# A change to a kernel

A Trainium2 kernel in Tile for eight cores. Each change is traced through the code before it is run; then its result is given, and at the end why.

## The inputs

From the reference program:

~~~python
kernel_name = 'mk_adj_resnorm_d2_adj_r2_9f2fad'
~~~

The reference program's inputs, by name, type and shape, before any split over the cores:

~~~text
x: bfloat16 [64, 128, 128]
adj: bfloat16 [64, 128, 128]
L0_gnn_W1: bfloat16 [128, 64]
L0_gnn_b1: bfloat16 [128]
L0_gnn_W2: bfloat16 [128, 128]
L0_gnn_b2: bfloat16 [128]
L0_gnn_Wa: bfloat16 [128, 128]
L0_gnn_Wd1: bfloat16 [128, 128]
L0_gnn_bd1: bfloat16 [128]
L0_gnn_Wd2: bfloat16 [128, 128]
L0_gnn_bd2: bfloat16 [128]
L1_gnn_weight: bfloat16 [128, 128]
L1_gnn_bias: bfloat16 [128]
~~~

## The kernel

This version passes the check below.

~~~python
import math
from contextlib import ExitStack
from concourse import mybir, bass
F32 = mybir.dt.float32
BF = mybir.dt.bfloat16
AF = mybir.ActivationFunctionType
OP = mybir.AluOpType
ET = mybir.EngineType
LN2 = math.log(2.0)
NB = 8
EPS = 1e-5
ORDER = [0, 1, 2, 3, 8, 4, 5, 6, 7]
POOL_S = {0, 1, 2, 3, 4, 5, 6}
ACT_EV = {1, 3, 5}
def input_shard_spec():
    ax = ("core_a", "core_b", "hbm")
    return {"x": (ax, None, None), "adj": (ax, None, None)}
def kernel(tc, ins, outs):
    nc = tc.nc
    out = outs[0]
    with ExitStack() as st:
        cst = st.enter_context(tc.sbuf_pool(name="cst", bufs=1))
        wk = st.enter_context(tc.sbuf_pool(name="wk", bufs=3))
        pbig = st.enter_context(tc.psum_pool(name="pbig", bufs=3))
        py = st.enter_context(tc.psum_pool(name="py", bufs=1))
        st.enter_context(tc.manual_schedule(engines={ET.PE, ET.Activation, ET.DVE, ET.Pool}))
        V, A, P, T = nc.vector, nc.scalar, nc.gpsimd, nc.tensor
        def big(dt=F32, n=1024):
            return pbig.tile([128, n], dt, name="big", tag="big")
        def bank(h, name, dt=F32):
            return py.tile([128, 512 if dt == F32 else 1024], dt, name=name, tag=f"y{h}")
        def con(shape, dt, name):
            return cst.tile(shape, dt, name=name)
        def vcopy(o, i):
            V.tensor_copy(out=o, in_=i)
        def acopy(o, i):
            A.activation(out=o, in_=i, func=AF.Copy)
        An = con([128, NB, 128], BF, "An")
        Xn = con([128, NB, 128], BF, "Xn")
        w1d = con([128, 128], BF, "w1d")
        w2n = con([128, 128], BF, "w2n")
        wan = con([128, 128], BF, "wan")
        wd1n = con([128, 128], BF, "wd1n")
        wd2n = con([128, 128], BF, "wd2n")
        WL = con([128, 128], BF, "WL")
        b1 = con([128, 1], BF, "b1")
        bd1 = con([128, 1], BF, "bd1")
        b2r = con([128, 128], BF, "b2r")
        bd2r = con([128, 128], BF, "bd2r")
        blr = con([128, 128], BF, "blr")
        S_, C_ = nc.sync.dma_start, nc.scalar.dma_start
        S_(out=An[:, 0:4, :], in_=ins["adj"][0:4].rearrange("b n m -> n b m"))
        C_(out=An[:, 4:8, :], in_=ins["adj"][4:8].rearrange("b n m -> n b m"))
        S_(out=w1d[:, 0:64], in_=ins["L0_gnn_W1"][:, :])
        C_(out=w2n[:], in_=ins["L0_gnn_W2"][:, :])
        S_(out=wan[:], in_=ins["L0_gnn_Wa"][:, :])
        C_(out=w1d[:, 64:128], in_=ins["L0_gnn_W1"][:, :])
        S_(out=Xn[:], in_=ins["x"][:, :, :].rearrange("b n m -> n b m"))
        C_(out=b2r[:], in_=ins["L0_gnn_b2"][:].partition_broadcast(128))
        S_(out=b1[:], in_=ins["L0_gnn_b1"][:].unsqueeze(1))
        S_(out=wd1n[:], in_=ins["L0_gnn_Wd1"][:, :])
        S_(out=wd2n[:], in_=ins["L0_gnn_Wd2"][:, :])
        S_(out=bd2r[:], in_=ins["L0_gnn_bd2"][:].partition_broadcast(128))
        S_(out=bd1[:], in_=ins["L0_gnn_bd1"][:].unsqueeze(1))
        S_(out=WL[:], in_=ins["L1_gnn_weight"][:, :])
        S_(out=blr[:], in_=ins["L1_gnn_bias"][:].partition_broadcast(128))
        A.preload_act_table(AF.Derivative_Erf)
        ones = con([128, 128], BF, "ones")
        P.memset(ones[:], 1.0)
        warm = bank(0, "warm")
        for _ in range(22):
            T.matmul(warm[:, 0:128], lhsT=ones[:], rhs=ones[:], start=True, stop=True)
        ident = con([128, 128], BF, "ident")
        P.affine_select(out=ident[:], in_=ones[:], compare_op=OP.is_equal, fill=0.0, base=0, pattern=[[-1, 128]], channel_multiplier=1)
        idd = con([128, 128, 2], BF, "idd")
        vcopy(idd[:], ident[:].unsqueeze(2).to_broadcast([128, 128, 2]))
        tri = con([128, 128], BF, "tri")
        P.affine_select(out=tri[:], in_=ones[:], compare_op=OP.is_gt, fill=0.0, base=0, pattern=[[1, 128]], channel_multiplier=-1)
        gi = con([128, 1], mybir.dt.int32, "gi")
        for h in range(2):
            P.iota(gi[64 * h:64 * h + 64, :], pattern=[[0, 1]], base=0, channel_multiplier=1)
        gb = con([128, 1], F32, "gb")
        V.tensor_scalar(out=gb[:], in0=gi[:], scalar1=-math.sqrt(0.5), scalar2=None, op0=OP.mult)
        gscale = math.sqrt(0.5) * 63.0 / 5.0
        iop = con([128, 2, 32], F32, "iop")
        P.memset(iop[:], -5.0)
        for h in range(2):
            P.iota(iop[:, h, 16 * h:16 * h + 16], pattern=[[1, 16]], base=1, channel_multiplier=0, allow_small_or_imprecise_dtypes=True)
        pid32 = con([128, 1], F32, "pid32")
        for h in range(4):
            P.iota(pid32[32 * h:32 * h + 32, :], pattern=[[0, 1]], base=0, channel_multiplier=1, allow_small_or_imprecise_dtypes=True)
        mhalf = con([128, NB], F32, "mhalf")
        P.memset(mhalf[:], -0.5)
        par = con([128, 2], F32, "par")
        V.tensor_scalar(out=par[:, 0:1], in0=pid32[:], scalar1=15.5, scalar2=None, op0=OP.is_lt)
        V.tensor_scalar(out=par[:, 1:2], in0=pid32[:], scalar1=15.5, scalar2=None, op0=OP.is_gt)
        NZ = con([128, NB, 128], BF, "NZ")
        AT2 = con([128, NB, 128, 2], BF, "AT2")
        A2d = con([128, NB, 128, 2], BF, "A2d")
        vals = con([128, NB + 1, 8], BF, "vals")
        vcmp = con([128, NB + 1, 8], BF, "vcmp")
        ov = con([128, NB], BF, "ov")
        k1 = con([128, NB], F32, "k1")
        Pm = con([128, NB, 32], BF, "Pm")
        WT = con([128, 5, 128], BF, "WT")
        W1T, W2T, WaT, Wd1T, Wd2T = (WT[:, k, :] for k in range(5))
        XT = con([128, NB, 128], BF, "XT")
        Wab = con([128, 128], BF, "Wab")
        b2c = con([128, 128], BF, "b2c")
        bd2c = con([128, 128], BF, "bd2c")
        rf = con([128, NB + 1, 128], BF, "rf")
        rb2 = con([128, NB, 128], BF, "rb2")
        G = {}
        def AT(b):
            return AT2[:, b, :, 0]
        def gauss_mm(grp):
            ep = big()
            for u, b in enumerate(grp):
                for q in range(4):
                    for hf in range(2):
                        lhs = vals[:, b, 4 * hf + q:4 * hf + q + 1].to_broadcast([128, 64])
                        T.matmul(ep[64 * hf:64 * hf + 64, 512 * u + 128 * q:512 * u + 128 * q + 128], lhsT=lhs, rhs=ident[:], start=True, stop=True)
            return ep
        def gauss_act(grp, ep):
            n = len(grp)
            g = con([128, 2, 512], BF, f"g{grp[0]}")
            A.activation(out=g[:, 0:n, :], in_=ep[:, 0:512 * n].rearrange("p (u n) -> p u n", u=n), func=AF.Derivative_Erf, bias=gb[:], scale=gscale)
            for u, b in enumerate(grp):
                G[b] = g[:, u, :]
        def gauss(grp):
            gauss_act(grp, gauss_mm(grp))
        def mkcmp(lo, hi):
            n = hi - lo
            eq = wk.tile([128, NB, 7], BF, name="eq")
            vcopy(vcmp[:, lo:hi, 0:1], vals[:, lo:hi, 0:1])
            V.tensor_tensor(out=eq[:, 0:n, :], in0=vals[:, lo:hi, 1:8], in1=vals[:, lo:hi, 0:7], op=OP.is_equal)
            V.scalar_tensor_tensor(out=vcmp[:, lo:hi, 1:8], in0=eq[:, 0:n, :], scalar=-1e30, in1=vals[:, lo:hi, 1:8], op0=OP.mult, op1=OP.add)
        Em, St, Ht, Mt = {}, {}, {}, {}
        def st_e(b):
            E = wk.tile([128, 4, 128, 2], BF, name="Em", bufs=5)
            src = AT2[:, b] if b < NB else Rc2[:]
            V.tensor_tensor(out=E[:], in0=src.unsqueeze(1).to_broadcast([128, 4, 128, 2]),
                            in1=vcmp[:, b, :].rearrange("p (a e) -> p a e", e=2).unsqueeze(2).to_broadcast([128, 4, 128, 2]), op=OP.is_equal)
            Em[b] = E
        def st_s(b):
            St[b] = []
            for e in range(1 if b < NB else 2):
                S = con([128, 4, 128, 2], BF, f"S{b}{e}")
                a2 = A2d[:, b] if b < NB else A2c[:, e]
                if b in POOL_S:
                    for sp in range(4):
                        P.tensor_tensor(out=S[:, sp], in0=Em[b][:, sp], in1=a2, op=OP.mult)
                else:
                    V.tensor_tensor(out=S[:], in0=Em[b][:], in1=a2.unsqueeze(1).to_broadcast([128, 4, 128, 2]), op=OP.mult)
                St[b].append(S)
        tvs = []
        for h in range(2):
            tp = big()
            for k in range(4):
                T.matmul(tp[:, 256 * k:256 * k + 256], lhsT=An[:, 4 * h + k, :], rhs=idd[:].rearrange("p a b -> p (a b)"), start=True, stop=True)
            tvs.append(tp[:].rearrange("p (b i e) -> p b i e", b=4, e=2))
        V.tensor_scalar(out=NZ[:], in0=An[:], scalar1=0.0, scalar2=None, op0=OP.not_equal)
        misc = bank(1, "misc")
        ct, cp, cp2, bp = misc[:, 0:128], misc[:, 128:256], misc[:, 256:384], misc[:, 384:512]
        for b in range(NB):
            T.matmul(ct[:, b:b + 1], lhsT=NZ[:, b, :], rhs=ones[:, 0:1], start=True, stop=True)
        wps = bank(0, "wps", BF)
        for k, src in enumerate((w1d, w2n, wan)):
            T.transpose(wps[:, 128 * k:128 * k + 128], src[:], ident[:])
        for k in range(4):
            V.max(out=vals[:, k, :], in_=tvs[0][:, k, :, 0])
        acopy(AT2[:, 0:4], tvs[0])
        e01 = gauss_mm([0, 1])
        V.tensor_scalar(out=ov[:], in0=ct[:, 0:NB], scalar1=8.5, scalar2=None, op0=OP.is_gt)
        T.matmul(ct[:, 8:16], lhsT=tri[:], rhs=ov[:], start=True, stop=True)
        for k in range(4):
            V.max(out=vals[:, 4 + k, :], in_=tvs[1][:, k, :, 0])
        acopy(AT2[:, 4:8], tvs[1])
        V.scalar_tensor_tensor(out=k1[:], in0=ct[:, 8:16], scalar=1.0, in1=ov[:], op0=OP.add, op1=OP.mult)
        gauss_act([0, 1], e01)
        gauss([2, 3])
        V.tensor_tensor(out=Pm[:].rearrange("p (a b) c -> p a b c", b=2), in0=iop[:].unsqueeze(1).to_broadcast([128, 4, 2, 32]),
                        in1=k1[:].rearrange("p (a b) -> p a b", b=2).unsqueeze(3).to_broadcast([128, 4, 2, 32]), op=OP.is_equal)
        for c in range(4):
            for e in range(2):
                T.matmul(cp[32 * c:32 * c + 32, :], lhsT=Pm[:, 2 * c + e, :], rhs=AT(2 * c + e), start=(e == 0), stop=(e == 1), skip_group_check=True)
        for b in range(NB):
            T.matmul(ct[:, 16 + b:17 + b], lhsT=AT(b), rhs=ones[:, 0:1], start=True, stop=True)
        mkcmp(0, NB)
        st_e(0)
        V.tensor_tensor(out=A2d[:, 0:2], in0=AT2[:, 0:2], in1=AT2[:, 0:2], op=OP.mult)
        st_s(0)
        vcopy(WT[:, 0:3, :], wps[:, 0:384].rearrange("p (b i) -> p b i", b=3))
        gauss([4, 5])
        xps = bank(0, "xps", BF)
        for b in range(NB):
            T.transpose(xps[:, 128 * b:128 * b + 128], Xn[:, b, :], ident[:])
        deg = con([128, NB], F32, "deg")
        nz = con([128, NB], F32, "nz")
        degs = con([128, NB], F32, "degs")
        dis = con([128, NB], F32, "dis")
        Ac = con([128, 128], BF, "Ac")
        v8 = con([128, 8], F32, "v8")
        Rc2 = con([128, 128, 2], BF, "Rc2")
        vcopy(Ac[:], cp)
        V.max(out=v8[:], in_=cp)
        V.tensor_scalar(out=deg[:], in0=ct[:, 16:16 + NB], scalar1=1.0, scalar2=None, op0=OP.add)
        acb = Ac[:].unsqueeze(2).to_broadcast([128, 128, 2])
        V.scalar_tensor_tensor(out=Rc2[:], in0=acb, scalar=v8[:, 7:8], in1=acb, op0=OP.is_lt, op1=OP.mult)
        V.tensor_scalar(out=nz[:], in0=deg[:], scalar1=0.0, scalar2=None, op0=OP.is_equal)
        V.max(out=vals[:, NB, :], in_=Rc2[:, :, 0])
        V.tensor_tensor(out=degs[:], in0=deg[:], in1=nz[:], op=OP.add)
        gauss([6, 7])
        st_e(1)
        mkcmp(NB, NB + 1)
        gauss([8])
        vcopy(XT[:], xps[:].rearrange("p (b i) -> p b i", b=NB))
        st_s(1)
        A.preload_act_table(AF.Softplus)
        b1f = con([128, 1], F32, "b1f")
        vcopy(b1f[:], b1[:])
        def st_h(b):
            g = G[b]
            hp = big()
            for hf in range(2):
                T.matmul(hp[:, 512 * hf:512 * hf + 512], lhsT=W1T[64 * hf:64 * hf + 64, :], rhs=g[64 * hf:64 * hf + 64, :], start=True, stop=True)
            h = wk.tile([128, 8, 128], BF, name="h")
            A.activation(out=h[:], in_=hp[:].rearrange("p (s n) -> p s n", s=8), func=AF.Softplus, bias=b1f[:], scale=math.sqrt(math.pi) / 2)
            Ht[b] = h
        rp = big()
        for b in range(NB):
            T.matmul(rp[:, 128 * b:128 * b + 128], lhsT=XT[:, b, :], rhs=WaT, start=True, stop=True)
        T.matmul(bp, lhsT=ones[:], rhs=W2T, start=True, stop=True)
        st_h(0)
        vcopy(rf[:, 0:NB, :], rp[:].rearrange("p (b i) -> p b i", b=NB))
        V.scalar_tensor_tensor(out=b2c[:], in0=bp, scalar=-LN2, in1=b2r[:], op0=OP.mult, op1=OP.add)
        V.tensor_tensor(out=A2d[:, 2:8], in0=AT2[:, 2:8], in1=AT2[:, 2:8], op=OP.mult)
        V.tensor_tensor(out=Wab[:], in0=WaT, in1=b2c[:], op=OP.mult)
        for c in range(4):
            for e in range(2):
                T.matmul(cp2[32 * c:32 * c + 32, :], lhsT=Pm[:, 2 * c + e, :], rhs=rf[:, 2 * c + e, :], start=(e == 0), stop=(e == 1), skip_group_check=True)
        st_e(2)
        st_s(2)
        rq = big()
        for b in range(NB):
            T.matmul(rq[:, 128 * b:128 * b + 128], lhsT=XT[:, b, :], rhs=Wab[:], start=True, stop=True)
        st_h(1)
        vcopy(rf[:, NB, :], cp2)
        vcopy(rb2[:], rq[:].rearrange("p (b i) -> p b i", b=NB))
        wq = bank(0, "wq", BF)
        for k, src in enumerate((wd1n, wd2n)):
            T.transpose(wq[:, 128 * k:128 * k + 128], src[:], ident[:])
        vcopy(WT[:, 3:5, :], wq[:, 0:256].rearrange("p (b i) -> p b i", b=2))
        bq = bank(1, "bq")
        T.matmul(bq[:, 0:128], lhsT=ones[:], rhs=Wd2T, start=True, stop=True)
        yT = []
        first = set()
        fen = con([1, 4], F32, "fen")
        A2c = con([128, 2, 128, 2], BF, "A2c")
        a2t = con([128, 128, 2], BF, "a2t")
        def ymm(b, lhsT, rhs):
            T.matmul(yT[b // 4][:, 128 * (b % 4):128 * (b % 4) + 128], lhsT=lhsT, rhs=rhs,
                     start=(b // 4) not in first, stop=True, skip_group_check=True)
            first.add(b // 4)
        def st_w(b):
            wp = big()
            for s in range(8):
                T.matmul(wp[:, 128 * s:128 * s + 128], lhsT=Ht[b][:, s, :], rhs=W2T, start=True, stop=True)
            m = wk.tile([128, 8, 128], BF, name="m")
            wv = wp[:].rearrange("p (s n) -> p s n", s=8)
            if b in ACT_EV:
                ws = wk.tile([128, 8, 128], BF, name="ws", bufs=2)
                acopy(ws[:], wv)
                wv = ws[:]
            V.tensor_tensor(out=m[:], in0=wv, in1=rf[:, b, :].unsqueeze(1).to_broadcast([128, 8, 128]), op=OP.mult)
            Mt[b] = m
        def st_y(b):
            m, Ss = Mt[b], St[b]
            if b < NB:
                ymm(b, rb2[:, b, :], A2d[:, b, :, 0])
                for s in range(8):
                    ymm(b, m[:, s, :], Ss[0][:, s // 2, :, s % 2])
            else:
                for c in (0, 2, 1, 3):
                    if c % 2:
                        vcopy(fen[:, c // 2:c // 2 + 1], yT[c // 2][0:1, 0:1])
                    sl = slice(32 * c, 32 * c + 32)
                    for e in range(2):
                        for s in range(8):
                            ymm(2 * c + e, m[sl, s, :], Ss[e][sl, s // 2, :, s % 2])
                for c in range(2):
                    vcopy(fen[:, 2 + c:3 + c], yT[c][0:1, 0:1])
        yS = con([128, NB, 128], BF, "yS")
        uS = con([128, NB, 128], BF, "uS")
        x1 = con([128, NB, 128], BF, "x1")
        ATn = con([128, NB, 128], BF, "ATn")
        Id = con([128, NB, 128], BF, "Id")
        tS = con([128, NB // 2, 2, 2, 64], BF, "tS")
        bd1f = con([128, 1], F32, "bd1f")
        def prep_d():
            P.tensor_tensor(out=dis[:], in0=degs[:], in1=mhalf[:], op=OP.pow)
            P.tensor_scalar(out=nz[:], in0=nz[:], scalar1=-1.0, scalar2=1.0, op0=OP.mult, op1=OP.add)
            P.tensor_tensor(out=dis[:], in0=dis[:], in1=nz[:], op=OP.mult)
        def prep_b(h):
            s4 = slice(4 * h, 4 * h + 4)
            ap_ = big()
            for k in range(4):
                o = ap_[:, 128 * k:128 * k + 128]
                T.matmul(o, lhsT=An[:, 4 * h + k, :], rhs=Id[:, 4 * h + k, :], start=(k == 0), stop=False, skip_group_check=True)
                T.matmul(o, lhsT=ident[:], rhs=Id[:, 4 * h + k, :], start=False, stop=True, skip_group_check=True)
            V.tensor_tensor(out=ATn[:, s4, :], in0=ap_[:, 0:512].rearrange("p (b i) -> p b i", b=4),
                            in1=dis[:, s4].unsqueeze(2).to_broadcast([128, 4, 128]), op=OP.mult)
        def ln_stats(src, n):
            st6 = wk.tile([128, 4, 6], F32, name="st6")
            mv = wk.tile([128, 4, 2], F32, name="mv")
            for k in range(n):
                V.bn_stats(out=st6[:, k, :], in_=src(k))
            for k in range(n):
                V.bn_aggr(out=mv[:, k, :], in_=st6[:, k, :])
            rs = wk.tile([128, 4], F32, name="rs")
            ve = wk.tile([128, 4], F32, name="ve")
            V.tensor_scalar(out=ve[:, 0:n], in0=mv[:, 0:n, 1], scalar1=EPS, scalar2=None, op0=OP.add)
            P.tensor_tensor(out=rs[:, 0:n], in0=ve[:, 0:n], in1=mhalf[:, 0:n], op=OP.pow)
            return mv, rs
        def ln_apply(src, dst, mv, rs, n, dve):
            if len(dve) < n:
                nm = wk.tile([128, 4], F32, name="nm")
                V.scalar_tensor_tensor(out=nm[:, 0:n], in0=mv[:, 0:n, 0], scalar=-1.0, in1=rs[:, 0:n], op0=OP.mult, op1=OP.mult)
            for k in range(n):
                if k in dve:
                    V.tensor_scalar(out=dst(k), in0=src(k), scalar1=mv[:, k, 0:1], scalar2=rs[:, k:k + 1], op0=OP.subtract, op1=OP.mult)
                else:
                    A.activation(out=dst(k), in_=src(k), func=AF.Identity, scale=rs[:, k:k + 1], bias=nm[:, k:k + 1])
        def node_group(lo, hi, mine, ps, dve1, dve2):
            n = hi - lo
            acopy(yS[:, lo:hi, :], yT[lo // 4][:, 128 * (lo % 4):128 * (lo % 4) + 128 * n].rearrange("p (b n) -> p b n", b=n))
            yield
            zp = ps()[:, 0:128 * n]
            T.matmul(zp, lhsT=Wd1T, rhs=yS[:, lo:hi, :], start=True, stop=True)
            A.activation(out=uS[:, lo:hi, :], in_=zp.rearrange("p (b n) -> p b n", b=n), func=AF.Softplus, bias=bd1f[:])
            yield
            wp = ps()[:, 0:128 * n]
            T.matmul(wp, lhsT=ident[:], rhs=Xn[:, lo:hi, :], start=True, stop=False, skip_group_check=True)
            T.matmul(wp, lhsT=ones[0:1, :], rhs=bd2c[0:1, :].unsqueeze(1).to_broadcast([1, n, 128]), start=False, stop=False, skip_group_check=True)
            for k in range(n):
                T.matmul(wp[:, 128 * k:128 * k + 128], lhsT=uS[:, lo + k, :], rhs=Wd2T, start=False, stop=True, skip_group_check=True)
            src = lambda k: wp[:, 128 * k:128 * k + 128]
            mv, rs = ln_stats(src, n)
            yield
            ln_apply(src, lambda k: x1[:, lo + k, :], mv, rs, n, dve1)
            yield
            tp = ps()[:, 0:128 * n]
            for k in range(n):
                T.matmul(tp[:, 128 * k:128 * k + 128], lhsT=x1[:, lo + k, :], rhs=ATn[:, lo + k, :], start=True, stop=True)
            for p in range(n // 2):
                acopy(tS[:, lo // 2 + p].rearrange("d k g i -> d g i k"), tp[:, 256 * p:256 * p + 256].rearrange("d (g i k) -> d g i k", g=2, k=2))
            yield
            op_ = ps()[:, 0:128 * n]
            opv = op_.rearrange("p (a k d) -> p a k d", k=2, d=128)
            T.matmul(op_, lhsT=ones[0:1, :], rhs=blr[0:1, :].unsqueeze(1).to_broadcast([1, n, 128]), start=True, stop=False, skip_group_check=True)
            x1v = x1[:, lo:hi, :].rearrange("p (a g) d -> p a g d", g=2)
            for k in range(2):
                for g in range(2):
                    T.matmul(opv[64 * g:64 * g + 64, :, k, :], lhsT=ident[:].rearrange("p (i k) -> p k i", k=2)[:, k, :], rhs=x1v[:, :, g, :],
                             start=False, stop=False, skip_group_check=True)
            for p in range(n // 2):
                for k in range(2):
                    T.matmul(opv[:, p, k, :], lhsT=tS[:, lo // 2 + p, k].rearrange("d g i -> d (g i)"), rhs=WL[:], start=False, stop=True, skip_group_check=True)
            src2 = lambda k: op_[:, 128 * k:128 * k + 128]
            mv, rs = ln_stats(src2, n)
            yield
            ln_apply(src2, lambda k: mine[:, k // 2, k % 2, :], mv, rs, n, dve2)
            yield
        groups = [(0, 4), (4, 6), (6, 8)]
        mines = [con([128, (hi - lo) // 2, 2, 128], BF, f"mine{lo}") for lo, hi in groups]
        evs = [con([128, 8, (hi - lo) // 2, 256], BF, f"every{lo}") for lo, hi in groups]
        orow = out[:, :, :].rearrange("(r a g) (i k) d -> a (g i) r (k d)", r=8, g=2, k=2)
        with tc.collective(replica_groups=[list(range(8))], shared_outs=[e[:] for e in evs], sems=3) as cc:
            def send(i):
                lo, hi = groups[i]
                inc = cc.remote_dma_broadcast_einops(evs[i][:].rearrange("p r a n -> p r (a n)"), mines[i][:].rearrange("p a k n -> p (a k n)"),
                                                     remote_sem=cc.sems[i], repeat="R p f -> S p R f")
                return inc
            def recv(i, inc):
                lo, hi = groups[i]
                cc.wait_inc(cc.sems[i], inc, acquire=[evs[i][:]])
                for a in range((hi - lo) // 2):
                    nc.sync.dma_start(out=orow[lo // 2 + a], in_=evs[i][:, :, a, :])
            V.tensor_tensor(out=a2t[:], in0=Rc2[:], in1=Rc2[:], op=OP.mult)
            st_e(3)
            st_s(3)
            V.scalar_tensor_tensor(out=bd2c[:], in0=bq[:, 0:128], scalar=-LN2, in1=bd2r[:], op0=OP.mult, op1=OP.add)
            for e in range(2):
                V.tensor_scalar(out=A2c[:, e], in0=a2t[:], scalar1=par[:, e:e + 1], scalar2=None, op0=OP.mult)
            vcopy(bd1f[:], bd1[:])
            yT.extend([bank(0, "yT0"), bank(1, "yT1")])
            gens = {}
            def step(g, k=1):
                for _ in range(k):
                    next(gens[g], None)
            prev = None
            for i, b in enumerate(ORDER):
                st_w(b)
                if prev is not None:
                    st_y(prev)
                if i + 2 < len(ORDER):
                    st_h(ORDER[i + 2])
                if i == 0:
                    st_e(8)
                    st_s(8)
                elif i == 1:
                    prep_d()
                    st_e(4)
                    st_s(4)
                    P.tensor_tensor(out=Id[:], in0=ident[:].unsqueeze(1).to_broadcast([128, NB, 128]),
                                    in1=dis[:].unsqueeze(2).to_broadcast([128, NB, 128]), op=OP.mult)
                elif i == 2:
                    st_e(5)
                    st_s(5)
                elif i == 3:
                    st_e(6)
                    st_s(6)
                elif i == 4:
                    st_e(7)
                    st_s(7)
                    prep_b(0)
                if prev == 8:
                    gens[0] = node_group(0, 4, mines[0], lambda: bank(0, "n0"), (), ())
                if 0 in gens:
                    step(0, 2)
                if i == 6:
                    prep_b(1)
                if prev == 5:
                    step(0, 9)
                    inc0 = send(0)
                    gens[1] = node_group(4, 6, mines[1], lambda: bank(0, "n1"), (1,), (1,))
                    step(1, 2)
                prev = b
            st_y(prev)
            step(1, 1)
            gens[2] = node_group(6, 8, mines[2], lambda: bank(1, "n2"), (1,), (1,))
            for _ in range(9):
                step(2)
                step(1)
            inc1 = send(1)
            inc2 = send(2)
            recv(0, inc0)
            recv(1, inc1)
            recv(2, inc2)
~~~

## The check

Each version is built for the chip and then run in the instruction-level simulator with its race detector on. The run must end, and the outputs must be finite and agree with the reference within bounds. A version can fail by a data race, a semaphore race, a deadlock, NaN or inf, wrong values, a read of memory that it has not written, or a refusal by the build. The simulator fills memory that was never written with NaN and refuses most reads of bytes that still belong to an earlier tile. Tile gives a tile its slot at its first write; tiles of one tag take their slots in the order in which the code first writes them, while other ready work may be reordered; a deadlock over slots is found when the kernel is built.

## Change 1, to the kernel above

~~~diff
--- before.py
+++ after.py
@@ -9,9 +9,9 @@
 LN2 = math.log(2.0)
 NB = 8
 EPS = 1e-5
-ORDER = [0, 1, 2, 3, 8, 4, 5, 6, 7]
-POOL_S = {0, 1, 2, 3, 4, 5, 6}
-ACT_EV = {1, 3, 5}
+ORDER = [0, 1, 8, 2, 3, 4, 5, 6, 7]
+POOL_S = {0, 1, 2, 3, 5, 6}
+ACT_EV = {1, 3, 5, 8, 7}
 def input_shard_spec():
     ax = ("core_a", "core_b", "hbm")
     return {"x": (ax, None, None), "adj": (ax, None, None)}
@@ -239,8 +239,6 @@
         for c in range(4):
             for e in range(2):
                 T.matmul(cp2[32 * c:32 * c + 32, :], lhsT=Pm[:, 2 * c + e, :], rhs=rf[:, 2 * c + e, :], start=(e == 0), stop=(e == 1), skip_group_check=True)
-        st_e(2)
-        st_s(2)
         rq = big()
         for b in range(NB):
             T.matmul(rq[:, 128 * b:128 * b + 128], lhsT=XT[:, b, :], rhs=Wab[:], start=True, stop=True)
@@ -386,64 +384,72 @@
                 cc.wait_inc(cc.sems[i], inc, acquire=[evs[i][:]])
                 for a in range((hi - lo) // 2):
                     nc.sync.dma_start(out=orow[lo // 2 + a], in_=evs[i][:, :, a, :])
-            V.tensor_tensor(out=a2t[:], in0=Rc2[:], in1=Rc2[:], op=OP.mult)
-            st_e(3)
-            st_s(3)
             V.scalar_tensor_tensor(out=bd2c[:], in0=bq[:, 0:128], scalar=-LN2, in1=bd2r[:], op0=OP.mult, op1=OP.add)
-            for e in range(2):
-                V.tensor_scalar(out=A2c[:, e], in0=a2t[:], scalar1=par[:, e:e + 1], scalar2=None, op0=OP.mult)
             vcopy(bd1f[:], bd1[:])
             yT.extend([bank(0, "yT0"), bank(1, "yT1")])
             gens = {}
-            def step(g, k=1):
-                for _ in range(k):
-                    next(gens[g], None)
+            NP = [lambda: bank(0, "n0"), lambda: bank(0, "n1"), lambda: bank(1, "n2")]
+            def emit_es(i):
+                if i == 0:
+                    st_e(2)
+                    st_s(2)
+                    V.tensor_tensor(out=a2t[:], in0=Rc2[:], in1=Rc2[:], op=OP.mult)
+                    for e in range(2):
+                        V.tensor_scalar(out=A2c[:, e], in0=a2t[:], scalar1=par[:, e:e + 1], scalar2=None, op0=OP.mult)
+                    st_e(8)
+                    st_s(8)
+                elif i == 1:
+                    st_e(3)
+                    st_s(3)
+                    prep_d()
+                elif i == 2:
+                    st_e(4)
+                    st_s(4)
+                    P.tensor_tensor(out=Id[:], in0=ident[:].unsqueeze(1).to_broadcast([128, NB, 128]),
+                                    in1=dis[:].unsqueeze(2).to_broadcast([128, NB, 128]), op=OP.mult)
+                elif i == 3:
+                    st_e(5)
+                    st_s(5)
+                elif i == 4:
+                    st_e(6)
+                    st_s(6)
+                    prep_b(0)
+                elif i == 5:
+                    st_e(7)
+                    st_s(7)
+                elif i == 6:
+                    prep_b(1)
+            live = []
+            incs = {}
+            def slot():
+                for g in list(live):
+                    if next(gens[g], "end") == "end":
+                        incs[g] = send(g)
+                        live.remove(g)
+            def launch(g):
+                lo, hi = groups[g]
+                gens[g] = node_group(lo, hi, mines[g], NP[g], (1,), (1,))
+                live.append(g)
             prev = None
-            for i, b in enumerate(ORDER):
-                st_w(b)
+            for i in range(len(ORDER) + 1):
+                b = ORDER[i] if i < len(ORDER) else None
+                if b is not None:
+                    st_w(b)
+                slot()
                 if prev is not None:
                     st_y(prev)
                 if i + 2 < len(ORDER):
                     st_h(ORDER[i + 2])
-                if i == 0:
-                    st_e(8)
-                    st_s(8)
-                elif i == 1:
-                    prep_d()
-                    st_e(4)
-                    st_s(4)
-                    P.tensor_tensor(out=Id[:], in0=ident[:].unsqueeze(1).to_broadcast([128, NB, 128]),
-                                    in1=dis[:].unsqueeze(2).to_broadcast([128, NB, 128]), op=OP.mult)
-                elif i == 2:
-                    st_e(5)
-                    st_s(5)
-                elif i == 3:
-                    st_e(6)
-                    st_s(6)
-                elif i == 4:
-                    st_e(7)
-                    st_s(7)
-                    prep_b(0)
-                if prev == 8:
-                    gens[0] = node_group(0, 4, mines[0], lambda: bank(0, "n0"), (), ())
-                if 0 in gens:
-                    step(0, 2)
-                if i == 6:
-                    prep_b(1)
+                emit_es(i)
+                if prev == 3:
+                    launch(0)
                 if prev == 5:
-                    step(0, 9)
-                    inc0 = send(0)
-                    gens[1] = node_group(4, 6, mines[1], lambda: bank(0, "n1"), (1,), (1,))
-                    step(1, 2)
+                    launch(1)
+                if prev == 7:
+                    launch(2)
+                slot()
                 prev = b
-            st_y(prev)
-            step(1, 1)
-            gens[2] = node_group(6, 8, mines[2], lambda: bank(1, "n2"), (1,), (1,))
-            for _ in range(9):
-                step(2)
-                step(1)
-            inc1 = send(1)
-            inc2 = send(2)
-            recv(0, inc0)
-            recv(1, inc1)
-            recv(2, inc2)
+            while live:
+                slot()
+            for g in range(len(groups)):
+                recv(g, incs[g])
~~~

### Trace

1. The diff, hunk by hunk.
   - Constants: `ORDER` becomes `[0, 1, 8, 2, 3, 4, 5, 6, 7]`. Block 4 leaves `POOL_S`, so `st_s(4)` moves to DVE. Blocks 7 and 8 join `ACT_EV`, which adds two `ws` tiles (tag `ws`, bufs=2).
   - `st_e(2)`/`st_s(2)` move from before `rq` into the main loop.
   - In the collective block, the `a2t`, `A2c` and `st_e(3)` work moves into `emit_es`. Node groups become generators in `live`, each stepped by `slot()` twice per trip.
   - `NP` gives groups 0 and 1 tag `y0` and group 2 tag `y1`, both with one slot. Group 0's apply splits change from `()` to `(1,)`. `recv` runs over `incs`.

2. `ORDER` and the accumulation banks. `ymm` uses `start=(b // 4) not in first`. With the new order, `st_y(0)` starts yT[0] and `st_y(8)` at c=2 starts yT[1]. The start flag clears written bits over the bank, and each later column set finds its bits clear and overwrites, as the Trainium skill describes for groups sharing a bank. Does block 8's bank start erase live sums? In yT[1] nothing came earlier, and yT[0] was started by block 0. The sums survive.

3. Row tiles in `st_y(8)`. Slices of 32 partitions make different row tiles write one bank. The c order 0, 2, 1, 3, with `vcopy(fen[...], yT[c // 2][0:1, 0:1])` before c=1 and c=3, puts a DVE read of the bank between them. Two closing `fen` copies follow before `st_y(2)`. The bytes they read in yT[1], column 0, are written at c=2 (b=4). These lines are intact in the new position.

4. Producers against first reads.
   - Block 8: at i=0 `emit_es` writes `a2t`, `A2c`, `Em[8]` and `S8`. `st_w(8)` is at i=2 and `st_y(8)` at i=3. `Ht[8]` comes from `st_h(ORDER[2])` at i=0, and `rf[:, NB, :]` is copied before the loop.
   - Block 2: `st_s(2)` at i=0, `st_h(2)` at i=1, `st_w(2)` at i=3, `st_y(2)` at i=4.
   - Block 7: `st_s(7)` at i=5, `st_y(7)` at i=9.
   - `prep_d` is at i=1, `Id` at i=2, `prep_b(0)` at i=4 and `prep_b(1)` at i=6. `ATn[:, 0:4]` is first read in group 0's fifth step.
   Each write precedes its read.

5. Rotating SBUF tags. `Em` has 5 slots and each is consumed by the `st_s` just after it. For `h` (3 slots), three are live at most: at i=0, Ht[0], Ht[1] and Ht[8]; `st_h(2)` at i=1 takes Ht[0]'s slot after `st_w(0)`. `m` has a current and a previous tile. `ws` is consumed inside its own `st_w`. Nothing is held too long.

6. Step timing of the generators. `node_group` has seven yields: (1) `yS` copy, (2) `zp` and Softplus, (3) `wp` and statistics, (4) first apply, (5) `tp` and `tS`, (6) `op_` and statistics, (7) second apply. The eighth `next` ends it. The values of prev are i=5: 3, i=6: 4, i=7: 5, i=8: 6, i=9: 7.
   - i=5: `launch(0)`, last `slot()`: g0 step 1.
   - i=6: g0 step 2, `st_y(4)`, g0 step 3.
   - i=7: g0 step 4, `st_y(5)`, `launch(1)`, then g0 step 5 and g1 step 1.
   - i=8: after `st_w(7)`, `slot()` gives g0 step 6, then g1 step 2. After `st_y(6)`, `slot()` gives g0 step 7, then g1 step 3.

7. Group 0 alone in tag `y0`. yT[0]'s last reader is step 1's `acopy`. `zp` is read by Softplus in step 2, before `wp` in step 3. `wp`'s last reads are in step 4, before `tp` in step 5. `tp` is read by the `tS` copies of step 5, before `op_` in step 6. Each tile is finished before the next is first written.

8. Both groups together at i=8. g0 step 6 writes `op_ = ps()[:, 0:128 * n]`, which is `bank(0, "n0")`, tag `y0`. Its readers are `ln_stats(src2, n)` in step 6 and `ln_apply(src2, ...)` in step 7. Directly after step 6, g1 step 2 calls `bank(0, "n1")`: the name differs, but the tag is f"y{h}" = `y0` and `py` has bufs=1. Can `zp`'s first write, `T.matmul(zp, lhsT=Wd1T, ...)`, get the slot? Only when `op_` is released, after the step 7 reads.

9. Can step 7 run while that matmul waits? Group 0 has n=4 and `dve2` is `(1,)`, so k=0, 2 and 3 go through `A.activation(out=dst(k), in_=src(k), func=AF.Identity, ...)` on ScalarE. In code order, ScalarE first meets g1 step 2's `A.activation(out=uS[:, lo:hi, :], in_=zp..., func=AF.Softplus, ...)`, which needs `zp`. `tc.manual_schedule(engines={ET.PE, ET.Activation, ET.DVE, ET.Pool})` puts these engines in written order, and the Trainium skill states ScalarE's queue is strict FIFO. So Softplus waits for `zp`, `zp` waits for `op_` to be freed, and `op_` waits for Identity reads queued behind Softplus. The loop is closed.

10. Did the code before the change meet this? There `step(0, 9)` exhausted group 0 and sent it before `gens[1]` existed. Groups 1 and 2, which did interleave, used tags `y0` and `y1`. That separation is what the new `slot()` removes for groups 0 and 1.

11. Remaining places. Group 2 launches at i=9 after `st_y(7)` on tag `y1`. yT[1]'s last reads are g1 step 1 and g2 step 1, both ahead of g2's `zp`. `bq` is read for `bd2c` before yT[1] is first written. `send` runs when a generator ends, so `incs` has all three keys before `recv`. The DVE and ScalarE reads of PSUM are of kinds already in the kernel, and no new operand touches GpSimd with PSUM.

12. Weighing. The wait cycle in tag `y0` at i=8 follows from written order and one slot, on any timing. No earlier fault was found in accumulation, row tiles or rotating tags. The one escape would be ScalarE running group 0's Identity calls ahead of group 1's Softplus, which the manual schedule speaks against. The forecast is a deadlock over the slot, most likely found at the build.

Verdict before the run: it deadlocks (chance of passing: 4 in 100).

### Result

The version deadlocked.

~~~text
concourse.bass_interp.DeadlockException: Deadlock detected!
Tile n1_864 (needed by I-865, InstMatmult from kernel.py::337) is waiting for a slot of tag 'y0' of pool 'py' (bufs=1); all of that tag's slots are held by n0_840.
If the tiles on a line above must be live at the same time, raise bufs= for their tag or give some of them another tag.
Core 0, ins I-866, InstActivation from kernel.py::338 deadlocked waiting for instruction I-865, InstMatmult from kernel.py::337 to complete in instruction I-866
Core 0, ins I-867, InstMatmult from kernel.py::260 deadlocked waiting for instruction I-865, InstMatmult from kernel.py::337 to start in instruction I-867
Core 0, ins I-868, InstMatmult from kernel.py::260 deadlocked waiting for instruction I-867, InstMatmult from kernel.py::260 to start in instruction I-868
Core 0, ins I-869, InstMatmult from kernel.py::260 deadlocked waiting for instruction I-868, InstMatmult from kernel.py::260 to start in instruction I-869
Core 0, ins I-875, InstMatmult from kernel.py::260 deadlocked waiting for instruction I-874, InstMatmult from kernels/tile
~~~

## Trying a fix

Steps 8 and 9 found it: `n1_864` is group 1's `zp`, `n0_840` group 0's `op_`; I-865 is the `zp` matmul, I-866 its Softplus. The new `slot()` interleaves both groups on `y0`. A repair must put `zp` behind group 0's seventh step; launching group 1 one slot later does.

~~~diff
--- before.py
+++ after.py
@@ -444,9 +444,9 @@
                 if prev == 3:
                     launch(0)
-                if prev == 5:
-                    launch(1)
                 if prev == 7:
                     launch(2)
                 slot()
+                if prev == 5:
+                    launch(1)
                 prev = b
             while live:
~~~

At i=8 the first `slot()` now runs group 0 step 6 and group 1 step 1, which only reads yT[1]; the second runs group 0 step 7 before group 1 writes `zp`. Every `y0` tile then has its last reader ahead of the next writer. Group 2 stays on `y1`, and no tile is added. The remaining risk is a fault in block 8's earlier place or the sends that the deadlock hid, which the code does not suggest. Chance of passing: 88 in 100.

The patched version passed the check.

The run confirms that launching group 1 one `slot()` later ends the wait cycle and that no second fault hid behind it; the patched version was not run on a chip. The patch cures the fault. It gives up one step of overlap between groups 0 and 1. The forecast's "which only reads yT[1]" leaves out that this `acopy` also writes `yS[:, 4:6, :]`. Its "A repair must put `zp` behind group 0's seventh step" is too strong: the message also offers more slots or another tag. More slots for `y0` would first need a bank freed, since the three two-bank `big` tiles and the tags `y0` and `y1` fill all eight.

## Why change 1 failed

The deciding rule is that a tag with `bufs=1` hands its slot on only after every reader of the old tile, and under `tc.manual_schedule` none of those readers may stand behind an instruction that needs the new tile. The slot rule is in the message, the engine order in the code and the Trainium skill.

On a chip. The build stops while the instructions are being ordered, so no program exists and nothing reaches a chip.

The trace in hindsight. The forecast of a deadlock was right, and steps 8 and 9 decided it. Step 6's count holds: seven yields, with group 0's sixth step and group 1's second step both in the first `slot()` at i=8. The result settles the one escape that step 12 left open: the build did not run Identity ahead of Softplus. The doubts closed in steps 2 to 5 and 11 agree with the pass of the patched version, which differs from the failing one only in where `launch(1)` stands.

To carry over. When a change interleaves generators that ran one after another, list the pool tag each takes at every step. With one slot, check that no use of the first generator's tile stands, in its engine's order, behind an instruction that depends on the first write of the second's tile, directly or through another engine. A read written later in the code than that first write is harmless when neither it nor anything ahead of it on its engine depends on that write, directly or through an engine's order.
